# A change to a kernel

A Trainium2 kernel in raw Bass. Each change is traced through the code before it is run; then its result is given, and at the end why.

## The inputs

From the reference program:

~~~python
kernel_name = 'mk_vit_tower_d1_tok_img256_r4_ecae91'
~~~

The reference program's inputs, by name, type and shape:

~~~text
x: float32 [32, 64, 64, 1]
L0_tok_p_w: float32 [3, 32]
L0_tok_p_b: float32 [32]
L0_tok_fw1: float32 [4, 32, 32, 12, 12, 2]
L0_tok_fw2: float32 [4, 32, 32, 12, 12, 2]
L0_tok_w_w: float32 [4, 32, 32]
L0_tok_w_b: float32 [4, 32]
L0_tok_bn_g: float32 [4, 32]
L0_tok_bn_b: float32 [4, 32]
L0_tok_q_w: float32 [32, 1]
L0_tok_q_b: float32 [1]
L0_attn_W_qkv: float32 [192, 64]
L0_attn_b_qkv: float32 [192]
L0_attn_kln_w: float32 [16, 1, 4]
L0_attn_kln_b: float32 [16, 1, 4]
L0_attn_vln_w: float32 [16, 1, 4]
L0_attn_vln_b: float32 [16, 1, 4]
L0_attn_W_proj: float32 [64, 64]
L0_attn_b_proj: float32 [64]
L0_ffn_Wr: float32 [64, 64]
L0_ffn_br: float32 [64]
L0_ffn_W1: float32 [64, 64, 128]
L0_ffn_b1: float32 [64, 128]
L0_ffn_W2: float32 [64, 128, 64]
L0_ffn_b2: float32 [64, 64]
~~~

## The kernel

This version passes the check below. Parts that the changes do not touch are left out, as marked.

~~~python
import concourse.bass as bass
from concourse import mybir
from contextlib import ExitStack
import numpy as np
B, S, CH, LAYERS = 32, 64, 32, 4
QG, JN = 4, 8
KX, KY = 24, 12
KG = KX // QG
GM = KG * KY * 2
NPIX = S * S
CW = 512
NC = NPIX // CW
YF = KY * 2
XB = 4
EPS = 1e-5
# ... lines 16 to 21 left out
def constants():
# ... lines 23 to 64 left out
    mask = np.kron(np.eye(16), np.ones((4, 4))) / S
# ... lines 66 to 68 left out
    out = dict(tri=tri, pid=pid, fxs=fxs.reshape(128, 128), fyw=fyw.reshape(128, 64), txs=txs.reshape(128, 256), tyx=tyx.reshape(128, 128),
               ident=np.eye(128), avg=avg, grid=grid, mask=mask, iota=iota,
               f1=f1.reshape(128, 96), f2=f2.reshape(128, 24), gs=gs.reshape(12, GM), tyl=tyl.reshape(128, 128), txl=txl.reshape(128, 256))
    return {k: np.ascontiguousarray(v.astype(np.float32)) for k, v in out.items()}
def vit_tower(nc, x, lift_w, fw, w_w, scales, q_w, q_b, W_qkv, b_qkv, kln_w, kln_b, vln_w, vln_b,
              W_proj, b_proj, Wr, br, w_first, w_two, w_one, b2, c_tri, c_pid, c_fxs, c_fyw, c_txs, c_tyx, c_ident, c_avg, c_grid, c_mask, c_iota,
# ... lines 75 to 80 left out
    with ctx:
        def sb(name, shape, dt=fp32):
            return ctx.enter_context(nc.sbuf_tensor(name, shape, dt))
        def sem(name):
            return ctx.enter_context(nc.semaphore(name))
        big = sb("big", [128, JN, NPIX])
# ... lines 87 to 116 left out
        def tail(n, rows=128):
            pos[0] += n
            return flat[0:rows, pos[0] - n:pos[0]]
        TT = 16
        res = tail(1024)
        xn, xc, sq = tail(1024), tail(2048), tail(2048)
        red, red2, red3 = tail(512), tail(512), tail(512)
        kv = tail(2048)
        xt, rt = tail(2048, 65), tail(2048, 65)
        qt, kvm, ct = tail(2048, 64), tail(2048, 64), tail(2048, 64)
        gl, lg, comb = tail(1024), tail(1024), tail(1024)
        mx, ixf, gate = tail(128), tail(128), tail(64)
        acc = tail(1024)
        first, second, chosen = tail(1024), tail(1024), tail(512).bitcast(bf16)
        pos_ = xc[:, 0:1024]
        ntile, base = tail(64), tail(64)
# ... lines 133 to 138 stand in the diff
        yg = tail(1024).rearrange("p (s n) -> p s n", s=4)
        ysel = [gl, lg]
        assert pos[0] <= JN * NPIX
        wpos = [0]
# ... lines 143 to 149 stand in the diff
        w1_all = [pool_[:, 13312 + n * 128:13440 + n * 128] for n in range(EXPERTS // 2)]
        w2_all += [modes[:, 1024 + n * 65:1088 + n * 65] for n in range(SLOT_TILES - EXPERTS)]
        w1_all += [modes[:, 3104 + n * 128:3232 + n * 128] for n in range((SLOT_TILES - EXPERTS) // 2)]
        w12 = modes[:, 1024:3104].rearrange("p (n c) -> p n c", c=65)
        b1_first = modes[:, 5152:5216]
# ... lines 155 to 157 left out
        tri16 = tailw(64, 128).bitcast(bf16)
        wmean = tailw(32, 65)
# ... lines 160 to 182 left out
        PA, PB, PC, PD = [[p[:, 0:512], p[:, 512:1024]] for p in pairs]
# ... lines 184 to 211 left out
        tail_in, ones_set, tail_chain = sem("tail_in"), sem("ones_set"), sem("tail_chain")
        pixels_sent, res_in = [sem("pixels_sent0"), sem("pixels_sent1")], sem("res_in")
        xn_ready, xt_full, xt_ready = sem("xn_ready"), sem("xt_full"), sem("xt_ready")
        var_ready, std_ready, sq_ready = sem("var_ready"), sem("std_ready"), sem("sq_ready")
        kv_full, q_full, qt_ready, kv_taken, kv_ready = (sem("kv_full"), sem("q_full"), sem("qt_ready"),
# ... lines 217 to 223 stand in the diff
        texf_ready, texr_full, texp_ready, slot_ready = (sem("texf_ready"), sem("texr_full"), sem("texp_ready"),
                                                         sem("slot_ready"))
        scattered, scattered_rest = sem("scattered"), sem("scattered_rest")
        first_sent, wd_in = sem("first_sent"), [sem(f"wd_in{s}") for s in range((SLOT_TILES - EXPERTS) // 4)]
        xg_in, yg_out = [sem(f"xg_in{s}") for s in range(XG)], [sem(f"yg_out{s}") for s in range(4)]
# ... lines 229 to 244 left out
        def _(sp):
# ... lines 246 to 253 left out
            sp.dma_start(liftr, lift_w[0:1, :].broadcast_to([24, CH])).then_inc(first_in, 16)
            sp.dma_start(ident[:, :], c_ident).then_inc(first_in, 16)
            sp.wait_ge(zeroed, 4)
            for g in range(QG):
                r = slice(g * CH, (g + 1) * CH)
# ... lines 259 to 265 left out
            def pixels(p, s):
# ... lines 267 to 273 left out
                for k in range(2):
                    for a in range(2):
                        for b in range(2):
                            c, r = s * 4 + k * 2 + b, (a * 2 + b) * 32
                            dst = pix[:, s, k * 512:(k + 1) * 512].rearrange("p (h n) -> p h n", h=2)
                            sp.dma_start(dst[r:r + 4], xv[2 * p + a, c]).then_inc(pix_in[s], 16)
                            if p == 0:
                                sp.dma_start(dst[r + 4:r + 7], gv[c]).then_inc(pix_in[s], 16)
            for i in range(4):
                load_weights(0, i)
            for q in range(QG):
                r = slice(q * CH, (q + 1) * CH)
# ... lines 286 to 291 left out
            for dst, src in ((fxs, c_fxs), (fyw, c_fyw), (txs, c_txs), (tyx, c_tyx), (avg, c_avg)):
                sp.dma_start(dst[:, :], src).then_inc(consts_in, 16)
            sp.dma_start(qb[:, :], q_b.rearrange("(a c) -> a c", a=1).broadcast_to([128, 1])).then_inc(consts_in, 16)
# ... lines 295 to 321 left out
            sp.dma_start(wlt, w_last).then_inc(low_in, 16)
            sp.dma_start(tyl, c_tyl).then_inc(low_in, 16)
            sp.wait_ge(v_full, 5)
            sp.dma_start(txl, c_txl).then_inc(low_in, 16)
# ... lines 326 to 332 stand in the diff
                sp.dma_start(lnwb[:, n * 64:(n + 1) * 64],
                             src.rearrange("h (a o) d -> a (h o d)", a=1).broadcast_to([128, 64])).then_inc(tail_in, 16)
            pv = pixels_out.rearrange("(q j) (h r n) -> r q j h n", q=QG, h=2, r=4)
            for j in range(JN):
                sp.wait_ge(b_free, B0 + LAYERS * BL - BF + j * 2 + 4)
                for r in range(4):
                    sp.dma_start(pv[r][:, j], proj[r * 32:r * 32 + QG, j, :, :]).then_inc(pixels_sent[j // 4], 16)
            for h in range(2):
                sp.wait_ge(pixels_sent[h], 256)
# ... lines 342 to 347 stand in the diff
            sp.dma_start(b1_first, w_first[:, 8192:8256]).then_inc(first_sent, 16)
            def tokens(g):
                src = slots_x[g * 512:(g + 1) * 512, :].rearrange("(k p) n -> p k n", k=4)
                sp.dma_start(xg[:, g % XG, :].rearrange("p (k n) -> p k n", k=4), src).then_inc(xg_in[g % XG], 16)
# ... lines 352 to 355 left out
            def further(n):
                r, e = slice((n % 2) * 64, (n % 2 + 1) * 64), bass.ds(es[n], 1)
# ... lines 358 to 378 left out
        def _(pool):
# ... lines 380 to 391 left out
            pool.memset(big[:, 0, 0:nz], 0.0).then_inc(zeroed, 1)
            pool.wait_ge(zeroed, 5)
            for h in range(2):
                pool.dma_start(slots_x[h * SLOT_TILES * 64:(h + 1) * SLOT_TILES * 64, :].rearrange("(p r) n -> p (r n)", p=128),
# ... lines 396 to 402 stand in the diff
                pool.memset(dst, value).then_inc(ones_set, 1)
# ... lines 404 to 409 stand in the diff
                                            None).then_inc(scattered if k * TT + t < NMOST else scattered_rest, 16)
            for g in range(GROUPS):
                pool.wait_ge(yg_ready, g + 1)
                pool.dma_start(slots_y[g * 512:(g + 1) * 512, :].rearrange("(k p) n -> p k n", k=4),
# ... lines 414 to 417 left out
            for part, count in enumerate(PARTS):
                for _ in range(count):
                    for k in range(2):
                        pool.indirect_dma_start(ysel[k][:, t * 64:(t + 1) * 64], None, slots_y,
                                                bass.IndirectOffsetOnAxis(ap=slot[:, k * TT + t:k * TT + t + 1],
# ... lines 423 to 425 left out
        def _(act):
# ... lines 427 to 429 left out
            def forward(l):
                for n in range(JN * 4):
                    v = big[:, n // 4, (n % 4) * 1024:(n % 4 + 1) * 1024]
                    act.activation(v, v, ACT.Relu, bias=bn[:, 9:10], scale=bn[:, 8:9]).then_inc(v_ready, 1)
            def negate(l):
                for i in range(STEPS):
                    act.wait_ge(w_in[i % 4], (2 * l + 1 + i // 4 if i % 4 < 2 else l + 1) * 16)
                    w = wslot[i % 4].rearrange("p (m r o) -> p m r o", m=24, r=2)[:, :, 0, :]
                    act.activation(w, w, ACT.Copy, scale=bn[:, 14:15]).then_inc(w_ready, 1)
            def inverse(l):
                def u_out(p, c, a):
                    full, free, P = ((c_full, c_free, PC), (d_full, d_free, PD))[a]
                    act.wait_ge(full, C0 + l * CL + p * NC + c + 1)
                    dst = big[:, 2 * p + a, :].rearrange("p (h k n) -> p k h n", h=2, k=NC)[:, c]
                    act.activation(dst, P[c % 2].rearrange("p (h n) -> p h n", h=2), ACT.Identity,
# ... lines 445 to 460 left out
            def negate_last(i):
# ... lines 462 to 466 left out
                act.activation(w, w, ACT.Copy, scale=bn[:, 14:15]).then_inc(w_ready, 1)
            def mixed_out(k):
                y = vlow[k].rearrange("p (b n) -> p b n", n=32)
                for v in range(2):
                    o = (k % 3) * 1024 + v * 512
                    act.wait_ge(v_taken, 2 * k + v + 1)
                    act.activation(y[:, :, v * 12:v * 12 + 12], banks[:, o:o + 384].rearrange("p (x b) -> p b x", b=B),
                                   ACT.Copy).then_inc(v_copied, 1)
# ... lines 475 to 485 left out
            for j in range(0, JN):
                for h in range(2):
                    act.wait_ge(v_free, j * NC + h * 4 + 8)
                    act.activation(proj[:, j, h, :], PB[h][:, :], ACT.Identity, bias=qbias[:, 0:1]).then_inc(b_free, 1)
            def deviation(n, scale, bias):
                act.wait_ge(var_ready, n)
                act.activation(red3[:, 0:bias], red2[:, 0:bias], ACT.Sqrt, scale=scale).then_inc(std_ready, 1)
            def xt_out(n):
                for b in range(4):
                    act.wait_ge(xt_full, n * 4 + b + 1)
                    act.activation(xt[0:64, b * 512:(b + 1) * 512], (PB + PC)[b][0:64, :], ACT.Copy).then_inc(xt_ready, 1)
# ... lines 497 to 518 stand in the diff
                act.wait_ge(xg_turned, g + 1)
                if g > 1:
                    act.wait_ge(hid_full, g - 1)
                act.activation(xgt[:, g % 2, :], PA[g % 2][:, 0:256], ACT.Copy).then_inc(xgt_ready, 1)
            def units(g):
# ... lines 524 to 526 left out
                for k in (0, 2):
                    done = act.activation(hid[:, g % 2, k * 128:(k + 1) * 128], (PB, PD)[g % 2][0][:, k * 64:k * 64 + 128],
# ... lines 529 to 542 left out
        def _(dve):
            for s, n in ((a_free, 2), (b_free, 2), (c_free, 2), (d_free, 2), (v_free, 4)):
                dve.sem_inc(s, n)
            def forward(l):
                a0, b0 = A0 + l * AL, B0 + l * BL
                last = l == LAYERS - 2
                def turn(j, i):
# ... lines 550 to 555 left out
                def rows_out(j):
# ... lines 557 to 567 left out
                    dve.sem_inc(dx_ready, 1)
                def spectra_out(j):
# ... lines 570 to 572 left out
                    src = P[:, :].rearrange("p (h n) -> p h n", h=2)[:, :, 0:384].rearrange("p h (m c) -> p m h c", c=16)
                    dst = spec.rearrange("p k x (j q) -> p j q k x", q=QG)[:, j]
                    if not last:
                        dst = spec.rearrange("p k x (j g s i) -> p j s g i k x", g=2, s=2, i=2)[:, j // 2, j % 2]
                    dve.transpose(dst, src).then_inc(free, 1)
                for j in range(JN + 2):
                    for i in range(4 if j < JN else 0):
                        turn(j, i)
# ... lines 581 to 584 left out
            def mixing(l):
                dve.tensor_copy(cur[:, :], params[:, l, :]).then_inc(cur_ready, 1)
                for n, base in ((1, 1024), (0, 2560)):
                    dve.wait_ge(m_full, 2 * l + 1)
                    P = banks[:, base:base + 1536]
                    src = bass.AP(P.tensor, P.offset, [P.ap[0], [1, 64], [512, 2], [64, 16]])
                    dve.transpose(ysp[:, n].rearrange("p r c b -> p (r c) b"), src).then_inc(m_free, 1)
                dve.wait_ge(m_full, 2 * l + 2)
                for h in range(2):
                    for r in range(2):
                        P = banks[:, r * 32 + h * 16:r * 32 + h * 16 + 1024]
                        src = bass.AP(P.tensor, P.offset, [P.ap[0], [1, 16], [512, 2], [64, 16]])
                        dve.transpose(ysp[:, 2, r, h * 16:(h + 1) * 16, :], src).then_inc(m_free, 1)
            def inverse(l):
                def turn(p, h):
# ... lines 600 to 603 left out
                    P = banks[:, 2048:4096] if p == 0 and h == 0 else banks[:, 0:2048]
                    src = P.rearrange("p (g k n) -> p n k g", g=QG, k=8)
                    dst = zt[:, p % 2].rearrange("p x (q c) -> p c q x", q=QG)[:, h * 16:(h + 1) * 16]
                    dve.transpose(dst, src).then_inc(z_free, 1)
                def take(p, c, a):
                    dve.wait_ge((c_free, d_free)[a], C0 + l * CL + p * NC + c + 3)
                    src = big[:, 2 * p + a, :].rearrange("p (h k n) -> p k h n", h=2, k=NC)[:, c]
                    dve.bn_stats(stats[:, (2 * p + a) * NC + c, :], src).then_inc(stat_done, 1)
                turn(0, 0)
                turn(0, 1)
                for p in range(JN // 2):
                    for c in range(NC):
                        take(p, c, 0)
                        take(p, c, 1)
                        if c in (2, 5) and p < JN // 2 - 1:
                            turn(p + 1, c // 3)
            def norm(l):
                n = [0]
                def step(ins):
                    n[0] += 1
                    ins.then_inc(bn_chain, 1)
                    dve.wait_ge(bn_chain, l * 5 + n[0])
                dve.wait_ge(stat_done, (l + 1) * JN * NC)
                dve.sem_inc(dve_past, 1)
                dve.bn_aggr(bn[:, 0:2], stats[:, :, :]).then_inc(bn_mm, 1)
                dve.wait_ge(bn_mm, l * 4 + 2)
                step(dve.tensor_tensor(bn[:, 3:4], bn[:, 0:1], PD[0][:, 0:1], ALU.subtract))
# ... lines 631 to 633 left out
                dve.tensor_scalar(bn[:, 4:5], PD[1][:, 1:2], EPS, None, ALU.add).then_inc(bn_sq, 1)
                dve.wait_ge(bn_sq, 2 * l + 2)
                step(dve.reciprocal(bn[:, 6:7], bn[:, 5:6]))
                step(dve.tensor_tensor(bn[:, 8:9], bn[:, 6:7], cur[:, 129:130], ALU.mult))
                step(dve.scalar_tensor_tensor(bn[:, 9:10], bn[:, 2:3], bn[:, 8:9], cur[:, 130:131], ALU.mult, ALU.add))
                dve.sem_inc(bn_done, 1)
            dve.wait_ge(first_in, NFIRST)
            dve.tensor_tensor(lsel.rearrange("p (m c) -> p m c", m=24), liftr.unsqueeze(1).to_broadcast([24, 24, CH]),
                              ident[0:24, 0:24].unsqueeze(2).to_broadcast([24, 24, CH]), ALU.mult).then_inc(lsel_ready, 1)
            for n, (P, full, free, k) in enumerate(((PA, a_full, a_free, 0), (PA, a_full, a_free, 1),
                                                    (PB, b_full, b_free, 0), (PB, b_full, b_free, 1))):
                dve.wait_ge(full, k + 1)
                dst = xk.rearrange("p (f n a) -> p f n a", f=2 * KX, n=B // 2)[:, :, n * 4:(n + 1) * 4, :]
                dve.tensor_copy(dst, P[k][0:64, 0:384].rearrange("p (n f a) -> p f n a", n=4, f=2 * KX)).then_inc(free, 1)
            dve.wait_ge(d_full, 1)
            dve.tensor_copy(gsum, PD[0][:, 0:GM]).then_inc(d_free, 1)
            for h in range(2):
                dve.wait_ge(c_full, h + 1)
                dve.tensor_copy(xsp[:, h * 384:(h + 1) * 384], PC[h][0:24, 0:384]).then_inc(c_free, 1)
            dve.wait_ge(d_free, 3)
            for k in range(6):
                full, free, P = ((a_full, a_free, pairs[0]), (b_full, b_free, pairs[1]))[k % 2]
                dve.wait_ge(full, 2 + k // 2 + 1)
                src = P[:, :].rearrange("p (h n) -> p h n", h=2)[:, :, 0:384].rearrange("p h (x b) -> p h x b", b=B)
                g = gsum[:, k * KX:(k + 1) * KX].rearrange("p (h x) -> p h x", h=2).unsqueeze(3).to_broadcast([128, 2, 12, B])
                dve.tensor_tensor(spec[:, k, 0:KX, :].rearrange("p (h x) b -> p h x b", h=2), src, g, ALU.add).then_inc(free, 1)
# ... lines 660 to 662 left out
            dve.sem_inc(lmix_ready, 1)
# ... lines 664 to 686 left out
            for g in range(QG):
                r = slice(g * 32, (g + 1) * 32)
# ... lines 689 to 706 left out
            def line_sums():
                dve.wait_ge(v_copied, 2)
                then(dve.tensor_tensor(y0, vlow[0][0:64].rearrange("p (b n) -> p n b", n=32)[:, 0:KX, :], first_x, ALU.subtract))
# ... lines 710 to 717 left out
            def second_moment(dst, stat, tmp):
                then(dve.bn_aggr(spare[:, 368 + tmp:370 + tmp], stat))
                then(dve.scalar_tensor_tensor(col[dst], col[tmp], col[tmp], col[tmp + 1], ALU.mult, ALU.add))
# ... lines 721 to 723 left out
            dve.tensor_tensor(gw.rearrange("p (g o) -> p g o", g=QG), PD[1][0:32, 64:192].rearrange("p (g o) -> p g o", g=QG),
                              cur[0:32, 0:32].unsqueeze(1).to_broadcast([32, QG, 32]), ALU.mult).then_inc(t1_taken, 1)
# ... lines 726 to 738 left out
            then(dve.tensor_scalar(bn[:, 3:4], bn[:, 3:4], EPS, None, ALU.add))
# ... lines 740 to 742 left out
            then(dve.tensor_tensor(col[7], col[7], col[6], ALU.subtract))
# ... lines 744 to 756 left out
            then(dve.reciprocal(bn[:, 6:7], bn[:, 5:6]))
# ... lines 758 to 761 left out
            then(dve.tensor_tensor(bn[:, 9:10], cur[:, 130:131], bn[:, 7:8], ALU.subtract))
# ... lines 763 to 766 left out
            dve.tensor_copy(shift, bn[:, 9:10].to_broadcast([128, 128])).then_inc(q_prep, 1)
            dve.sem_inc(bn_done, 1)
# ... lines 769 to 772 left out
            dve.transpose(turned_p[:, 1024:1536], PC[0]).then_inc(p1_turned, 1)
            dve.wait_ge(p1_turned, 2)
            for r in range(2):
                src = turned_p.rearrange("p (k j m) -> p j m k", k=6, m=32)[:, :, r:r + 3:2]
                dve.tensor_copy(xlow[:, :, r, :].rearrange("p j (h k) -> p j h k", h=2), src).then_inc(p1_ready, 1)
# ... lines 778 to 781 left out
            def step(ins):
                n[0] += 1
                ins.then_inc(tail_chain, 1)
                dve.wait_ge(tail_chain, n[0])
            def spread(a, k):
# ... lines 787 to 797 stand in the diff
                step(dve.tensor_tensor(c, grouped(src, 64), spread(red[:, 0:TT], 64), ALU.subtract))
                step(dve.tensor_tensor(w, c, c, ALU.mult))
                step(dve.tensor_reduce(red2[:, 0:TT], w, mybir.AxisListType.X, ALU.add))
# ... lines 801 to 808 stand in the diff
            step(dve.tensor_scalar(wmean, wmean, 0.25, None, ALU.mult))
            step(dve.tensor_tensor(w4, w4, spread(wmean, 4), ALU.subtract))
            dve.wait_ge(res_in, 128)
            dve.wait_ge(low_full, 1)
# ... lines 813 to 856 stand in the diff
                for t in range(b * 8, b * 8 + 8):
                    top = dve.max_index(ixs[:, t * 8:t * 8 + 8], mx[:, t * 8:t * 8 + 8], lg[:, t * 64:t * 64 + 64])
                step(top)
            step(dve.tensor_copy(ixf, ixs[:, :]))
            m8, i8 = grouped(mx, 8), grouped(ixf, 8)
            it = iota.unsqueeze(1).to_broadcast([128, TT, 64])
            f3, s3, c3 = grouped(first, 64), grouped(second, 64), grouped(comb, 64)
            step(dve.tensor_tensor(f3, it, i8[:, :, 0:1].to_broadcast([128, TT, 64]), ALU.is_equal))
            step(dve.tensor_tensor(s3, it, i8[:, :, 1:2].to_broadcast([128, TT, 64]), ALU.is_equal))
            step(dve.tensor_tensor(chosen, first, second, ALU.add))
            dve.sem_inc(chosen_ready, 1)
            step(dve.tensor_tensor(gate[:, 0:16], m8[:, :, 1], m8[:, :, 0], ALU.subtract))
            dve.sem_inc(dif_ready, 1)
            step(dve.tensor_scalar(ixf, ixf, 128.0, None, ALU.mult))
            e8 = grouped(ixf, 8)
            dve.wait_ge(ones_set, 5)
            dve.wait_ge(tot_full, 1)
            step(dve.tensor_scalar(base, PC[0][:, 0:64], 1.0 / 128, -0.50390625, ALU.mult, ALU.add))
            step(dve.tensor_scalar(base, base, 12582912.0, None, ALU.add))
            step(dve.tensor_scalar(ntile, base, -12582912.0, 0.0, ALU.add, ALU.max))
            step(dve.tensor_copy(run[0][:, 64:128], ntile))
            for k in range(6):
                a, b = run[k % 2], run[(k + 1) % 2]
                step(dve.tensor_tensor(b[:, 64:128], a[:, 64:128], a[:, 64 - 2 ** k:128 - 2 ** k], ALU.add))
            ends = run[0][:, 64:128]
            step(dve.tensor_tensor(base, ends, ntile, ALU.subtract))
            step(dve.tensor_tensor(base, base, iota, ALU.subtract))
            step(dve.tensor_scalar(base, base, 128.0, float((EXPERTS - 1) * 128), ALU.mult, ALU.add))
            dve.wait_ge(pos_full, 1)
            step(dve.scalar_tensor_tensor(grouped(sq[:, 0:1024], 64), grouped(pairs[1], 64), 128.0,
                                          base.unsqueeze(1).to_broadcast([128, TT, 64]), ALU.is_ge, ALU.mult))
            step(dve.tensor_tensor(pos_, pairs[1], sq[:, 0:1024], ALU.add))
            for n_, hot in enumerate((first, second)):
                step(dve.tensor_tensor(sq[:, 0:1024], pos_, hot, ALU.mult))
                s_ = slice(n_ * TT, (n_ + 1) * TT)
                step(dve.tensor_reduce(slotf[:, s_], grouped(sq[:, 0:1024], 64), mybir.AxisListType.X, ALU.add))
                step(dve.tensor_tensor(slotf[:, s_], slotf[:, s_], e8[:, :, n_], ALU.add))
                dve.tensor_copy(slot[:, s_], slotf[:, s_]).then_inc(slot_ready, 1)
            step(dve.tensor_scalar(sq[:, 0:64], ends, pid[:, 0:1], None, ALU.is_le))
            step(dve.tensor_reduce(texf, sq[:, 0:64], mybir.AxisListType.X, ALU.add))
            step(dve.tensor_scalar(texf, texf, float(EXPERTS - 1), None, ALU.min))
            dve.sem_inc(texf_ready, 1)
# ... lines 899 to 902 left out
            step(dve.reciprocal(gate[:, 48:64], gate[:, 32:48]))
            step(dve.tensor_tensor(gate[:, 32:48], gate[:, 16:32], gate[:, 48:64], ALU.mult))
            step(dve.tensor_tensor(f3, f3, spread(gate[:, 48:64], 64), ALU.mult))
            step(dve.tensor_tensor(s3, s3, spread(gate[:, 32:48], 64), ALU.mult))
            step(dve.tensor_tensor(comb, first, second, ALU.add))
            dve.sem_inc(comb_ready, 1)
            def units(g):
# ... lines 910 to 912 left out
                for k in (1, 3):
                    done = dve.tensor_scalar(hid[:, g % 2, k * 128:(k + 1) * 128], (PB, PD)[g % 2][1][:, k * 64 - 64:k * 64 + 64],
                                             b1_all[4 * g + k], 0.0, ALU.add, ALU.max)
                done.then_inc(odd_ready, 1)
            def outputs(g):
# ... lines 918 to 920 left out
                dve.tensor_copy(yg[:, g % 4, :], PC[g % 2][:, 0:256]).then_inc(yg_ready, 1)
# ... lines 922 to 929 left out
            for b in range(4):
                dve.wait_ge(ct_full, b + 1)
                dve.tensor_copy(ct[:, b * 512:(b + 1) * 512], (PB + PC)[b][0:64, :]).then_inc(ct_ready, 1)
            for b in range(2):
                dve.wait_ge(bias_full, b + 1)
                s_ = slice(b * 512, (b + 1) * 512)
                step(dve.tensor_tensor(acc[:, s_], PD[b][:, :], res[:, s_], ALU.add))
            t = 0
            for part, count in enumerate(PARTS):
                s_, t0 = slice(t * 64, (t + count) * 64), t
                dve.wait_ge(gathered[part], count * 32)
                for k, g0 in ((0, 48), (1, 32)):
                    y = grouped(ysel[k][:, s_], 64)
                    step(dve.tensor_tensor(y, y, spread(gate[:, g0 + t0:g0 + t0 + count], 64), ALU.mult))
                    step(dve.tensor_tensor(acc[:, s_], acc[:, s_], ysel[k][:, s_], ALU.add))
                dve.sem_inc(sum_ready, 1)
                t += count
        @block.tensor
        def _(pe):
            pe.wait_ge(images_in, 5 * 16)
            for n in range(B // 2):
                P, full = ((PA, a_full), (PB, b_full))[n // 8]
# ... lines 952 to 958 left out
            for h in range(2):
                for a in range(2):
                    o = a * KX * B + h * 384
                    mm = pe.matmul(PC[h][0:24, 0:384], f2[:, a, :], xk[:, o:o + 384], start=(a == 0), stop=(a == 1))
# ... lines 963 to 965 left out
            for k in range(6):
                full, free, P = ((a_full, a_free, PA), (b_full, b_free, PB))[k % 2]
# ... lines 968 to 976 left out
            def forward(l):
                fa, fb, fc, fd = A0 + l * AL, B0 + l * BL, C0 + l * CL + CI, D0 + l * CL + CI
                single = l == LAYERS - 2
                def gram_of(j):
                    for i in range(4):
                        pe.wait_ge(vt_ready, (l * JN + j) * 4 + i + 1)
                        for k in range(16):
                            o, m = (i % 2) * 1024 + k * 64, slice((k % 2) * 64, (k % 2 + 1) * 64)
# ... lines 985 to 989 left out
                def rows(j):
# ... lines 991 to 993 left out
                    for h in range(2):
                        for g in range(4):
                            src = vt[:, (2 * j + g % 2) % 3, :].rearrange("p (x h c) -> p h x c", x=32, h=2)
                            for q in range(QG):
                                r, m = slice(q * 32, (q + 1) * 32), slice(g * 32, (g + 1) * 32)
                                c = slice((g // 2) * 16, (g // 2 + 1) * 16)
                                last = pe.matmul((PA + PB)[q][m, :], fyw[r, h * 32:(h + 1) * 32], src[r, h, :, c],
# ... lines 1001 to 1004 left out
                def columns(j):
                    full, free, P, base = ((c_full, c_free, PC, fc), (d_full, d_free, PD, fd))[0 if single else j % 2]
                    pe.wait_ge(dx_ready, l * JN + j + 1)
                    pe.wait_ge(free, base + (j if single else j // 2) + 2)
                    for r in range(2):
                        for k in range(2):
                            for c in range(2):
                                m = slice(c * 64, (c + 1) * 64)
                                src = dx[m, :, :, r * 16 + k * 6:r * 16 + k * 6 + 6].rearrange("p q c f -> p q f c")
                                last = pe.matmul(P[c][k * 64:(k + 1) * 64, 0:384], fxs[m, r * 64:(r + 1) * 64], src,
# ... lines 1015 to 1055 left out
            def inverse(l, first):
                base = C0 + l * CL
                def spread(p, h):
                    if p > 0:
                        pe.wait_ge(z_free, l * JN + 2 * p + h)
                    out_banks = PC + PD if p == 0 and h == 0 else PA + PB
                    for t in range(2):
                        for r in range(2):
                            for a in range(2):
                                for g in range(QG):
                                    m, j = slice(g * 32, (g + 1) * 32), 2 * p + a
                                    o = out_banks[g][a * 64:(a + 1) * 64, t * 192:(t + 1) * 192]
                                    last = pe.matmul(o, txs[m, r * 128 + t * 64:r * 128 + t * 64 + 64],
                                                     ysp[m, :, r, h * 16:(h + 1) * 16, j * 4:j * 4 + 4], start=(r == 0), stop=(r == 1))
                    last.then_inc(z_full, 1)
                def conv(p, c):
                    pe.wait_ge(c_free, base + p * NC + c + 1)
                    pe.wait_ge(d_free, base + p * NC + c + 1)
                    for s in range(2):
                        for g in range(2):
                            r, m = slice(g * 64, (g + 1) * 64), slice(s * 64, (s + 1) * 64)
                            src = big[r, 2 * p + s, :].rearrange("p (h k n) -> p k h n", h=2, k=NC)[:, c]
                            pe.matmul((PC, PD)[g][c % 2][m, :], cur[r, r], src, start=True, stop=False)
                def lift(p, c):
                    pe.wait_ge(pix_in[c // 4], (p + 2) * 128)
                    b, o = c % 2, (c // 2 % 2) * 512
                    for a in range(2):
                        pe.wait_ge((c_free, d_free)[a], base + p * NC + c + 1)
                        r = slice((a * 2 + b) * 32, (a * 2 + b + 1) * 32)
                        pe.matmul((PC, PD)[a][b][:, :], lmix[r, :], pix[r, c // 4, o:o + 512], start=True, stop=False)
                def rows(p, c):
                    pe.wait_ge(z_free, l * JN + 2 * p + 2)
                    for k in range(4):
                        for a in range(2):
                            full, P = ((c_full, PC), (d_full, PD))[a]
                            m = slice(a * 64, (a + 1) * 64)
# ... lines 1092 to 1099 left out
                spread(0, 0)
                pe.wait_ge(m_free, 6 * l + 6)
                spread(0, 1)
                pe.wait_ge(z_free, l * JN + 1)
                for p in range(JN // 2):
                    for c in range(NC):
# ... lines 1106 to 1110 left out
                        if c in (2, 5) and p < JN // 2 - 1:
                            spread(p + 1, c // 3)
# ... lines 1113 to 1136 left out
            def mixed(k):
# ... lines 1138 to 1143 left out
                for t in range(2):
                    if t == 1:
                        pe.wait_ge(m_turn, k + 1)
                    for x_ in range(12):
                        for h in range(2):
                            r, v = slice(h * 64, (h + 1) * 64), (t + h) % 2
# ... lines 1150 to 1184 left out
            for k in range(6):
                for q in range(QG):
                    s_ = spec[:, k].rearrange("p x (j q) -> p q j x", q=QG)[:, q]
                    last = pe.matmul(low_part(k, q), minus_p, s_, start=False, stop=(k % 2 == 1))
            last.then_inc(p1_full, 1)
            pe.matmul(PD[0][:, 402:403], shift, qcol[:, 0:1], start=True, stop=True).then_inc(q_prep, 1)
            for j in range(JN):
                for c in range(NC):
# ... lines 1193 to 1195 left out
                    pe.matmul(PB[c // 4][r:r + 32, :], qscaled[:, :], big[:, j, c * CW:(c + 1) * CW], start=True,
                              stop=True).then_inc(v_free, 1)
            pe.wait_ge(p1_ready, 2)
            for j in range(JN):
                for r in range(2):
                    for q in range(QG):
                        m, o = slice(q * 32, (q + 1) * 32), (4 + q) * 512 + (j // 4) * 128
# ... lines 1203 to 1207 left out
            for h in range(2):
                for x2 in range(2):
                    for t in range(2):
                        for q in range(QG):
                            for i in range(4):
                                r, o = slice(i * 32, i * 32 + KY), i * 512 + h * 128 + x2 * 64
# ... lines 1214 to 1218 left out
            def keep_busy(n, bank):
                for _ in range(n):
                    pe.matmul(bank[:, 256:512], marks_bf[:, 0:128], marks_bf[:, 0:256], start=True, stop=True)
            def tokens_to_columns(src, banks_, full):
                for t in range(TT):
                    last = pe.transpose(banks_[t // 4][0:64, (t % 4) * 128:(t % 4 + 1) * 128], src[:, t * 64:(t + 1) * 64],
# ... lines 1225 to 1248 stand in the diff
                for j in range(h * 4, h * 4 + 4):
                    for x2 in range(2):
                        for q in range(QG):
                            r, o = slice(q * 32, (q + 1) * 32), (j * 2 + x2) * 128
                            last = pe.matmul((PA + PB)[q][0:64, j * 64:(j + 1) * 64], kv[r, o:o + 64],
                                             kv[r, o + 64:o + 128], start=(x2 == 0), stop=(x2 == 1))
# ... lines 1255 to 1270 stand in the diff
                last = pe.matmul(PA[t // 8][:, (t % 8) * 64:(t % 8 + 1) * 64], rt[:, t * 128:(t + 1) * 128], wproj[:, :],
# ... lines 1272 to 1284 stand in the diff
            keep_busy(64, PD[1])
            pe.wait_ge(chosen_ready, 1)
            pe.wait_ge(ones_set, 5)
            for t in range(TT):
                last = pe.matmul(PC[0][:, 0:64], ones_m[:, :], chosen[:, t * 64:(t + 1) * 64], start=(t == 0), stop=(t == TT - 1))
            last.then_inc(tot_full, 1)
            for b in range(2):
                pe.matmul(PB[b][:, :], tri16[:, :], chosen[:, b * 512:(b + 1) * 512], start=True, stop=False)
            for s in range(TT - 1):
                for b in range(2):
                    lo = max(s + 1, 8 * b)
                    n = 8 * b + 8 - lo
                    if n > 0:
                        earlier = chosen[:, s * 64:(s + 1) * 64].unsqueeze(1).to_broadcast([128, n, 64])
                        last = pe.matmul(PB[b][:, (lo - 8 * b) * 64:512], ones_m[:, :], earlier, start=False, stop=(s == 8 * b + 6))
            last.then_inc(pos_full, 1)
            pe.wait_ge(texf_ready, 1)
            pe.matmul(PD[0][0:1, 0:128], texf[:, 0:1], ident[:, :], start=True, stop=True).then_inc(texr_full, 1)
            def turn(g):
                if g > 1:
                    pe.wait_ge(xgt_ready, g - 1)
                    keep_busy(2, PA[g % 2])
                pe.wait_ge(xg_in[g % XG], g // XG * 16 + 16)
                for k in range(2):
                    last = pe.transpose(PA[g % 2][:, k * 128:(k + 1) * 128], xg[:, g % XG, k * 128:(k + 1) * 128], ident[:, :])
                last.then_inc(xg_turned, 1)
            def hidden(g):
# ... lines 1312 to 1317 left out
                for k in range(4):
                    r, o = slice((k % 2) * 64, (k % 2 + 1) * 64), slice(k // 2 * 128, (k // 2 + 1) * 128)
                    last = pe.matmul((PB, PD)[g % 2][k % 2][:, o], w1_all[2 * g + k // 2][r, :], xgt[r, g % 2, o], start=True,
                                     stop=True)
                last.then_inc(hid_full, 1)
            def outputs(g):
# ... lines 1324 to 1327 left out
                for k in range(4):
                    last = pe.matmul(PC[g % 2][:, k * 64:(k + 1) * 64], hid[:, g % 2, k * 128:(k + 1) * 128], w2_all[4 * g + k],
# ... lines 1330 to 1333 left out
            keep_busy(44, PA[0])
            pe.wait_ge(scattered_rest, (32 - NMOST) * 16)
            keep_busy(12, PA[0])
            turn(0)
            turn(1)
            hidden(0)
            for g in range(GROUPS):
                if g + 2 < GROUPS:
                    turn(g + 2)
# ... lines 1343 to 1347 left out
            tokens_to_columns(comb, PB + PC, ct_full)
            pe.wait_ge(ct_ready, 4)
            for t in range(TT):
# ... lines 1351 to 1420 left out
~~~

## The check

Each version is built for the chip and then run in the instruction-level simulator with its race detector on. The run must end, and the outputs must be finite and agree with the reference within bounds. A version can fail by a data race, a semaphore race, a deadlock, NaN or inf, wrong values, a read of memory that it has not written, or a refusal by the build. The simulator fills memory that was never written with NaN and refuses most reads of bytes that still belong to an earlier tile. The race detector takes semaphore waits and drains, with what follows from them, as order. Queue order serves between TensorE's matmuls and transposes, except in the row-tile case below; on another engine it does not order a compute instruction's write after an earlier compute instruction's read, whatever the distance. It also counts as data races, when nothing orders them, two engines on one PSUM bank and 32-partition quadrant, reads included; two matmuls from different row tiles of one tiling mode into one bank and quadrant; and two Pool instructions in which different Q7 cores both read or both write the same 16 partitions, the cores being counted from each operand's start partition. A wait on an engine's compute instruction covers its earlier compute instructions. Most reads of SBUF or PSUM bytes last written under another tensor's name are refused, padding included.

## Change 1, to the kernel above

~~~diff
--- before.py
+++ after.py
@@ -133,6 +133,7 @@
         run = [tail(128), tail(128)]
         slotf, texf = tail(32), tail(1)
         ones_m = tail(64).bitcast(bf16)
+        brb, wrc, mean64 = tail(64), tail(64, 64), tail(64, 64)
         xg = modes[:, 5632:7680].rearrange("p (s n) -> p s n", s=XG)
         xgt = tail(512).rearrange("p (s n) -> p s n", s=2)
         hid = tail(1024).rearrange("p (s n) -> p s n", s=2)
@@ -143,7 +144,7 @@
         def tailw(n, rows):
             wpos[0] += n
             return modes[0:rows, wpos[0] - n:wpos[0]]
-        wqkv, wproj, wroute = tailw(192, 65), tailw(64, 65), tailw(64, 65)
+        wqkv, wproj, wroute = tailw(192, 65), tailw(64, 65), tailw(64, 64)
         b2all, mask, iota, lnwb = tailw(64, 64), tailw(64, 64), tailw(64, 128), tailw(256, 128)
         tri, pid = tailw(128, 128), tailw(1, 128)
         w2_all = [pool_[:, 9216 + n * 64:9280 + n * 64] for n in range(EXPERTS)]
@@ -217,7 +218,9 @@
                                                          sem("kv_taken"), sem("kv_ready"))
         kvm_full, kvm_ready, att_full, rt_ready = sem("kvm_full"), sem("kvm_ready"), sem("att_full"), sem("rt_ready")
         proj_full, gelu_ready, lg_full = sem("proj_full"), sem("gelu_ready"), sem("lg_full")
-        lg_ready, pos_full = sem("lg_ready"), sem("pos_full")
+        pos_full = sem("pos_full")
+        res_ready, rstd_ready, xn2_ready = sem("res_ready"), sem("rstd_ready"), sem("xn2_ready")
+        mean_full, centred, br_in = sem("mean_full"), sem("centred"), sem("br_in")
         dif_ready, exp_ready, comb_ready = sem("dif_ready"), sem("exp_ready"), sem("comb_ready")
         ct_full, ct_ready, bias_full = sem("ct_full"), sem("ct_ready"), sem("bias_full")
         slots_zeroed, chosen_ready, tot_full = sem("slots_zeroed"), sem("chosen_ready"), sem("tot_full")
@@ -326,7 +329,7 @@
             sp.wait_ge(bn_done, LAYERS)
             for dst, src in ((wqkv[0:64, :], W_qkv), (wqkv[64:65, :], b_qkv.rearrange("(a n) -> a n", a=1)),
                              (wproj[0:64, :], W_proj), (wproj[64:65, :], b_proj.rearrange("(a n) -> a n", a=1)),
-                             (wroute[0:64, :], Wr), (wroute[64:65, :], br.rearrange("(a n) -> a n", a=1)),
+                             (wroute[0:64, :], Wr),
                              (b2all, b2), (mask, c_mask), (iota, c_iota), (tri, c_tri), (pid, c_pid)):
                 sp.dma_start(dst, src).then_inc(tail_in, 16)
             for n, src in enumerate((kln_w, vln_w, kln_b, vln_b)):
@@ -342,6 +345,7 @@
                 for q in range(QG):
                     sp.dma_start(res[q * 32:(q + 1) * 32, h * 512:(h + 1) * 512].rearrange("p (j n) -> p j n", j=4),
                                  pixels_out[q * JN + h * 4:q * JN + h * 4 + 4].rearrange("j (xp n) -> xp j n", xp=32)).then_inc(res_in, 16)
+            sp.dma_start(brb, br.rearrange("(a n) -> a n", a=1).broadcast_to([128, 64])).then_inc(br_in, 16)
             sp.wait_ge(low_full, 1)
             for n in range(4):
                 sp.dma_start(pool_[:, 9216 + n * 2048:11264 + n * 2048], w_first[:, n * 2048:(n + 1) * 2048]).then_inc(first_sent, 16)
@@ -396,7 +400,7 @@
                                big[:, 0, 0:nz]).then_inc(slots_zeroed, 16)
             for h in range(2):
                 pool.wait_ge(pixels_sent[h], 256)
-            fills = ((xt[64:65, :], 1.0), (rt[64:65, :], 1.0), (ones_m[:, :], 1.0), (run[0][:, 0:64], 0.0), (run[1][:, 0:64], 0.0))
+            fills = ((xt[64:65, :], 1.0), (rt[64:65, :], 1.0), (ones_m[:, :], 1.0), (run[0][:, 0:64], 0.0), (run[1][:, 0:64], 0.0), (mean64, 1.0 / 64))
             for n, (dst, value) in enumerate(fills):
                 if n:
                     pool.wait_ge(ones_set, n)
@@ -404,6 +408,7 @@
             pool.wait_ge(slots_zeroed, 32)
             for k in range(2):
                 pool.wait_ge(slot_ready, k + 1)
+                pool.wait_ge(xn2_ready, TT)
                 for t in range(TT):
                     pool.indirect_dma_start(slots_x, bass.IndirectOffsetOnAxis(ap=slot[:, k * TT + t:k * TT + t + 1], axis=0),
                                             xn[:, t * 64:(t + 1) * 64],
@@ -497,22 +502,23 @@
             deviation(1, 1.0, TT)
             xt_out(0)
             for b in range(4):
-                act.wait_ge(kv_taken, b + 1)
-                act.activation(sq[:, b * 512:(b + 1) * 512], xc[:, b * 512:(b + 1) * 512], ACT.Square).then_inc(sq_ready, 1)
+                act.wait_ge(kv_full, b + 1)
+                act.activation(sq[:, b * 512:(b + 1) * 512], (PA + PB)[b][:, :], ACT.Square).then_inc(sq_ready, 1)
+            deviation(2, 1.0 / 3, 512)
             for b in range(4):
                 act.wait_ge(q_full, b + 1)
                 act.activation(qt[:, b * 512:(b + 1) * 512], (PC + PD)[b][0:64, :], ACT.Copy).then_inc(qt_ready, 1)
-            deviation(2, 1.0 / 3, 512)
             act.preload_act_table(ACT.Gelu)
             for b in range(2):
                 act.wait_ge(proj_full, b + 1)
                 act.activation(gl[:, b * 512:(b + 1) * 512], PA[b][:, :], ACT.Gelu).then_inc(gelu_ready, 1)
             act.preload_act_table(ACT.Sqrt)
+            xt_out(1)
             deviation(3, 1.0, TT)
-            xt_out(1)
-            for b in range(2):
-                act.wait_ge(lg_full, b + 1)
-                act.activation(lg[:, b * 512:(b + 1) * 512], PA[b][:, :], ACT.Copy).then_inc(lg_ready, 1)
+            act.wait_ge(rstd_ready, 1)
+            for t in range(TT):
+                act.activation(xn[:, t * 64:(t + 1) * 64], xc[:, t * 64:(t + 1) * 64], ACT.Copy,
+                               scale=red3[:, t:t + 1]).then_inc(xn2_ready, 1)
             act.wait_ge(dif_ready, 1)
             act.activation(gate[:, 16:32], gate[:, 0:16], ACT.Exp).then_inc(exp_ready, 1)
             def turned(g):
@@ -787,11 +793,7 @@
                 return a.unsqueeze(2).to_broadcast([a.shape[0], a.shape[1], k])
             def grouped(a, k):
                 return a.rearrange("p (g k) -> p g k", k=k)
-            def over_deviation(dst, groups, k):
-                step(dve.reciprocal(red3[:, 0:groups], red3[:, 0:groups]))
-                step(dve.tensor_tensor(grouped(dst, k), grouped(xc[:, 0:groups * k], k), spread(red3[:, 0:groups], k),
-                                       ALU.mult))
-            def normalise(src, dst, turn):
+            def moments(src, turn):
                 c, w = grouped(xc[:, 0:1024], 64), grouped(sq[:, 0:1024], 64)
                 step(dve.tensor_reduce(red[:, 0:TT], grouped(src, 64), mybir.AxisListType.X, ALU.add))
                 step(dve.tensor_scalar(red[:, 0:TT], red[:, 0:TT], 1.0 / 64, None, ALU.mult))
@@ -801,8 +803,8 @@
                 step(dve.tensor_scalar(red2[:, 0:TT], red2[:, 0:TT], 1.0 / 64, EPS, ALU.mult, ALU.add))
                 dve.sem_inc(var_ready, 1)
                 dve.wait_ge(std_ready, turn)
-                over_deviation(dst, TT, 64)
-            dve.wait_ge(tail_in, 15 * 16)
+                step(dve.reciprocal(red3[:, 0:TT], red3[:, 0:TT]))
+            dve.wait_ge(tail_in, 14 * 16)
             step(dve.tensor_copy(tri16[:, :], tri[:, :]))
             w4 = grouped(wqkv[:, 64:192], 4)
             step(dve.tensor_reduce(wmean, w4, mybir.AxisListType.X, ALU.add))
@@ -813,44 +815,59 @@
             r4 = res.rearrange("p (h l n) -> p l h n", h=2, l=4)
             step(dve.tensor_tensor(r4, r4, banks[:, 0:2048].rearrange("p (l n) -> p l n", l=4)[:, :, 0:256]
                                    .rearrange("p l (h n) -> p l h n", h=2), ALU.add))
-            normalise(res, xn, 1)
+            moments(res, 1)
+            step(dve.tensor_tensor(grouped(xn, 64), grouped(xc[:, 0:1024], 64), spread(red3[:, 0:TT], 64), ALU.mult))
             dve.sem_inc(xn_ready, 1)
-            for b in range(4):
-                dve.wait_ge(kv_full, b + 1)
-                dve.tensor_copy(xc[:, b * 512:(b + 1) * 512], (PA + PB)[b][:, :]).then_inc(kv_taken, 1)
+            dve.wait_ge(mean_full, 1)
+            dve.tensor_tensor(wrc, wroute[0:64, :], PD[0][0:64, 0:64], ALU.subtract).then_inc(centred, 1)
+            def weighted(b):
+                w_ = lnwb[:, 0:128].unsqueeze(1).to_broadcast([128, 4, 128])
+                dve.tensor_tensor(grouped(xc[:, b * 512:(b + 1) * 512], 128), grouped((PA + PB)[b][:, :], 128), w_,
+                                  ALU.mult).then_inc(kv_taken, 1)
             for b in range(4):
                 dve.wait_ge(sq_ready, b + 1)
+                if b > 0:
+                    weighted(b - 1)
                 step(dve.tensor_reduce(red2[:, b * 128:(b + 1) * 128], grouped(sq[:, b * 512:(b + 1) * 512], 4),
                                        mybir.AxisListType.X, ALU.add))
             dve.sem_inc(var_ready, 1)
+            weighted(3)
+            dve.wait_ge(kv_taken, 4)
             dve.wait_ge(std_ready, 2)
-            step(dve.tensor_scalar(red3[:, 0:512], red3[:, 0:512], EPS, None, ALU.add))
             kv3 = kv.rearrange("p (t n) -> p t n", t=TT)
             for h in range(2):
                 s_, r = slice(h * 1024, (h + 1) * 1024), red3[:, h * 256:(h + 1) * 256]
+                step(dve.tensor_scalar(r, r, EPS, None, ALU.add))
                 step(dve.reciprocal(r, r))
                 step(dve.tensor_tensor(grouped(kv[:, s_], 4), grouped(xc[:, s_], 4), spread(r, 4), ALU.mult))
-                for n0_, op in ((0, ALU.mult), (1, ALU.add)):
-                    wb = lnwb[:, n0_ * 128:(n0_ + 1) * 128].unsqueeze(1).to_broadcast([128, TT // 2, 128])
-                    half = kv3[:, h * TT // 2:(h + 1) * TT // 2]
-                    step(dve.tensor_tensor(half, half, wb, op))
+                b_ = lnwb[:, 128:256].unsqueeze(1).to_broadcast([128, TT // 2, 128])
+                half = kv3[:, h * TT // 2:(h + 1) * TT // 2]
+                step(dve.tensor_tensor(half, half, b_, ALU.add))
                 dve.sem_inc(kv_ready, 1)
             for q in range(QG):
                 dve.wait_ge(kvm_full, q + 1)
-                step(dve.tensor_tensor(grouped(kvm[:, q * 512:(q + 1) * 512], 64), grouped((PA + PB)[q][0:64, :], 64),
-                                       mask.unsqueeze(1).to_broadcast([64, JN, 64]), ALU.mult))
-            dve.sem_inc(kvm_ready, 1)
+                dve.tensor_tensor(grouped(kvm[:, q * 512:(q + 1) * 512], 64), grouped((PA + PB)[q][0:64, :], 64),
+                                  mask.unsqueeze(1).to_broadcast([64, JN, 64]), ALU.mult).then_inc(kvm_ready, 1)
             for b in range(4):
                 dve.wait_ge(att_full, b + 1)
                 dve.tensor_tensor(rt[0:64, b * 512:(b + 1) * 512], (PC + PD)[b][0:64, :], xt[0:64, b * 512:(b + 1) * 512],
                                   ALU.add).then_inc(rt_ready, 1)
             step(dve.tensor_tensor(res, res, xn, ALU.add))
-            dve.wait_ge(gelu_ready, 2)
-            step(dve.tensor_tensor(res, res, gl, ALU.add))
-            normalise(res, xn, 3)
-            dve.sem_inc(xn_ready, 1)
             for b in range(2):
-                dve.wait_ge(lg_ready, b + 1)
+                dve.wait_ge(gelu_ready, b + 1)
+                s_ = slice(b * 512, (b + 1) * 512)
+                dve.tensor_tensor(res[:, s_], res[:, s_], gl[:, s_], ALU.add).then_inc(res_ready, 1)
+            dve.wait_ge(res_ready, 2)
+            moments(res, 3)
+            dve.sem_inc(rstd_ready, 1)
+            dve.wait_ge(br_in, 16)
+            for b in range(2):
+                dve.wait_ge(lg_full, b + 1)
+                s_ = slice(b * 512, (b + 1) * 512)
+                step(dve.tensor_tensor(grouped(lg[:, s_], 64), grouped(PA[b][:, :], 64), spread(red3[:, b * 8:b * 8 + 8], 64),
+                                       ALU.mult))
+                step(dve.tensor_tensor(grouped(lg[:, s_], 64), grouped(lg[:, s_], 64),
+                                       brb.unsqueeze(1).to_broadcast([128, 8, 64]), ALU.add))
                 for t in range(b * 8, b * 8 + 8):
                     top = dve.max(mx[:, t * 8:t * 8 + 8], lg[:, t * 64:t * 64 + 64])
                 step(top)
@@ -1225,24 +1242,25 @@
                                         ident[:, :])
                     if t % 4 == 3:
                         last.then_inc(full, 1)
-            keep_busy(48, PD[1])
+            keep_busy(84, PD[1])
+            pe.wait_ge(tail_in, 14 * 16)
+            pe.wait_ge(ones_set, 6)
+            pe.matmul(PD[0][0:64, 0:64], mean64, wroute[0:64, :], start=True, stop=True).then_inc(mean_full, 1)
             pe.wait_ge(xn_ready, 1)
             tokens_to_columns(xn, PB + PC, xt_full)
-            pe.wait_ge(tail_in, 15 * 16)
-            pe.wait_ge(ones_set, 2)
-            pe.wait_ge(xt_ready, 4)
             for t in range(TT):
+                if t % 4 == 0:
+                    pe.wait_ge(xt_ready, (t // 4) + 1 if t < 8 else 4)
                 last = pe.matmul((PA + PB)[t // 4][:, (t % 4) * 128:(t % 4 + 1) * 128], xt[:, t * 128:(t + 1) * 128],
                                  wqkv[:, 64:192], start=True, stop=True)
                 if t % 4 == 3:
                     last.then_inc(kv_full, 1)
+            pe.wait_ge(centred, 1)
             for b in range(4):
                 pe.matmul((PC + PD)[b][0:64, :], wqkv[:, 0:64], xt[:, b * 512:(b + 1) * 512], start=True,
                           stop=True).then_inc(q_full, 1)
             pe.wait_ge(kv_taken, 1)
-            keep_busy(24, PA[0])
-            pe.wait_ge(sq_ready, 4)
-            keep_busy(40, PA[0])
+            keep_busy(64, PA[0])
             pe.wait_ge(kv_taken, 4)
             for h in range(2):
                 pe.wait_ge(kv_ready, h + 1)
@@ -1255,16 +1273,15 @@
                             if j == JN - 1 and x2 == 1:
                                 last.then_inc(kvm_full, 1)
             pe.wait_ge(qt_ready, 4)
-            keep_busy(16, PD[1])
-            pe.wait_ge(kvm_ready, 1)
-            for j in range(JN):
-                for q in range(QG):
+            for q in range(QG):
+                pe.wait_ge(kvm_ready, q + 1)
+                for j in range(JN):
                     qv = qt[:, j * 256:(j + 1) * 256].rearrange("p (x n) -> p x n", x=2)[:, :, q * 32:(q + 1) * 32]
                     o = (PC + PD)[j // 2][0:64, (j % 2) * 256:(j % 2 + 1) * 256]
                     last = pe.matmul(o.rearrange("p (x n) -> p x n", x=2)[:, :, q * 32:(q + 1) * 32],
                                      kvm[:, q * 512 + j * 64:q * 512 + (j + 1) * 64], qv, start=True, stop=True)
-                if j % 2 == 1:
-                    last.then_inc(att_full, 1)
+                    if q == QG - 1 and j % 2 == 1:
+                        last.then_inc(att_full, 1)
             for t in range(TT):
                 if t % 4 == 0:
                     pe.wait_ge(rt_ready, t // 4 + 1)
@@ -1272,13 +1289,12 @@
                                  start=True, stop=True)
                 if t % 8 == 7:
                     last.then_inc(proj_full, 1)
-            pe.wait_ge(gelu_ready, 2)
-            keep_busy(60, PD[1])
-            pe.wait_ge(xn_ready, 2)
-            tokens_to_columns(xn, PB + PC, xt_full)
-            pe.wait_ge(xt_ready, 8)
+            pe.wait_ge(res_ready, 2)
+            tokens_to_columns(res, PB + PC, xt_full)
             for t in range(TT):
-                last = pe.matmul(PA[t // 8][:, (t % 8) * 64:(t % 8 + 1) * 64], xt[:, t * 128:(t + 1) * 128], wroute[:, :],
+                if t % 4 == 0:
+                    pe.wait_ge(xt_ready, 4 + t // 4 + 1)
+                last = pe.matmul(PA[t // 8][:, (t % 8) * 64:(t % 8 + 1) * 64], xt[0:64, t * 128:(t + 1) * 128], wrc,
                                  start=True, stop=True)
                 if t % 8 == 7:
                     last.then_inc(lg_full, 1)
~~~

### Trace

1. The hunks, in order.
- Tail: `brb` (64 columns, 128 rows), `wrc` and `mean64` (64 columns, 64 rows) come out of `big`; `xgt`, `hid` and `yg` shift by 192 columns.
- `wroute` drops from 65 rows to 64, same columns.
- Semaphores: `lg_ready` goes; `res_ready`, `rstd_ready`, `xn2_ready`, `mean_full`, `centred`, `br_in` arrive.
- SP: the `br` load into `wroute[64:65]` goes; `brb` is loaded with `br_in`.
- Pool: a sixth fill, `mean64`; scatters wait for `xn2_ready` at 16.
- ACT: squares read `(PA + PB)[b]`; `deviation(2)` moves before the `qt` copies; `xt_out(1)` moves before `deviation(3)`; 16 scaled copies write `xn` from `xc` and `red3`; the `lg` copies go.
- DVE: `normalise` becomes `moments`; `wrc`, `weighted(b)`, per-bank `kvm_ready`, split `res` add, logits scaled from PSUM.
- PE: the mean matmul into `PD[0]`, finer `xt_ready` waits, `q`-outer attention, transposes of `res`, router matmuls with `wrc`.

2. Counts. SP increments `tail_in` for wqkv 2, wproj 2, wroute 1, five constants and four `lnwb` parts: 14 DMAs. Both waits use `14 * 16`. `brb` has its own semaphore. Pool fills run n = 0..5, so `ones_set` reaches 6, as PE's first wait asks; the later waits for 5 also hold. These match.

3. Space and ownership. The printed tail calls sum to 30177 columns with the new 192, against `JN * NPIX` = 32768; the starting `pos` is left out, and growth is 768 bytes per partition. `brb` is issued after both `pixels_sent` waits, the second following `proj` copies that follow PE's last reads of `big`. Pool takes the same waits before `mean64`. All lie in tensor `big`, so the name is constant.

4. Mean matmul. `pe.wait_ge(tail_in, 14 * 16)` and `ones_set` 6 cover both operands. The output is `PD[0][0:64, 0:64]`, K = 64. DVE meanwhile reads banks 0..3, a different set. DVE reads `PD[0]` after `mean_full`, and PE rewrites it for `q` only after `centred`. Each column of `wrc` then sums to zero, so `res @ wrc` equals the centred product. It closes.

5. KV matmuls. t = 0 waits `xt_ready` 1, t = 4 waits 2, t = 8 waits 4. Tokens 0..7 write `PA`, whose last reader was the `r4` add, before `xn_ready`. Tokens 8..15 write `PB`, which ACT has finished by `xt_ready` 4. `xt` row 64 is filled by `ones_set` 6.

6. Can ACT's squares and `weighted` meet in one bank? The PSUM page of the Trainium skill counts two engines on one bank and quadrant as a collision even for reads. At b = 1 DVE has `sq_ready` 2 and reads bank 0, while ACT may be on bank 2. At b = 3 DVE reads bank 2 after `sq_ready` 4. `weighted(3)` also follows `sq_ready` 4. No meeting. `keep_busy(64, PA[0])` follows `kv_taken` 1, hence square 0 and `weighted(0)`. `dve.wait_ge(kv_taken, 4)` orders DVE's own `xc` writes before the reads.

7. KV values. `lnwb[:, 0:128]` holds `kln_w` and `vln_w`, `128:256` the biases. Multiplying by the weight before the reciprocal changes only rounding. `deviation(2)` needs `var_ready` 2, which needs only `sq_ready` 4, already issued on ACT. No cycle with `qt`.

8. Attention. PE needs `kvm_ready` q + 1 before reading chunk q; DVE increments four times. Every matmul is a lone start and stop on disjoint columns, so cleared bits do not lose data. `att_full` fires at q = 3, j = 1, 3, 5, 7, when bank j // 2 is complete in all four column groups. `qt_ready` 4 frees `PC` and `PD`. Closed.

9. `res`. The `xn` add is chained; each half waits for `gelu_ready` and increments `res_ready`; both DVE and PE wait for 2. PE's transposes write `PB` and `PC`: DVE's reads of them ended by `kvm_ready` 4 and `rt_ready` 4. ACT overwrites `xt` after `xt_full` 5, which follows `res_ready` 2 and so DVE's last `xt` read. The router matmul into `PA` waits for `xt_ready` 5, later on ACT than both Gelu reads. Closed.

10. ACT's scaled copies. Writer: `act.activation(xn[...], xc[:, t * 64:(t + 1) * 64], ...)` for t = 0..15, after `rstd_ready` 1. That orders the `xc` and `red3` values before the reads. Earlier `xn` readers, PE's transposes and DVE's `res + xn`, are also ordered. Pool's scatter waits for 16. Read-after-write is sound.

11. Who next writes `xc`, and is that write behind these reads? `pos_ = xc[:, 0:1024]`, the exact 1024 columns that ACT reads. DVE writes it in `step(dve.tensor_tensor(pos_, pairs[1], sq[:, 0:1024], ALU.add))`. DVE's waits between `rstd_ready` and there are: `br_in` 16, `lg_full` 1 and 2, its own `tail_chain`, `ones_set` 5, `tot_full` 1, `pos_full` 1.
- `lg_full`: PE behind `xt_ready` 8. ACT gives those in `xt_out(1)`, which stands before `deviation(3)` and the scaled copies, so it covers none of them.
- `tot_full` and `pos_full`: PE behind `chosen_ready` (DVE) and `ones_set` (Pool fills, before any `xn2_ready` wait).
- `br_in`: an SP load, with no wait on ACT's copies.
- `std_ready` 3 is older than the copies.
`xn2_ready` is awaited by Pool alone, and DVE waits for no scatter before `pos_`. `exp_ready`, which ACT gives after the copies, is not awaited anywhere in the printed run from the router to `pos_`; the only left-out DVE lines nearby come after `texf_ready`. PE is printed whole from the router to `pos_full`.

12. Could that path close through the old structure? Formerly `xc` was read only by DVE in `over_deviation`, chained. Now ACT reads it with no release back to DVE. The engines are independent, as the overview of the Trainium skill says, and only semaphores order them. DVE's many steps in between make corrupted values unlikely, but duration is not order. The ACT reads at t = 0..15 and the DVE write are unordered on every schedule.

13. Remaining places. `red3` is read by both engines and not rewritten in the printed lines. `lg` comes from `PA[b]` after `lg_full`, while PE is in the other bank. Logits are scaled by token, `red3[:, b * 8:b * 8 + 8]`, then `brb` is added: shapes 8 × 64. The scaled `xn` is the same value as before. Nothing here fails earlier.

14. Weighing. Counts, banks, values and waits hold up to the router. The single fault is the write-after-read on `xc[:, 0:1024]`, ACT's 16 copies against DVE's `pos_`. It does not depend on timing for a detector that works from waits. The forecast is a data race in SBUF.

Verdict before the run: it fails with a data race (chance of passing: 5 in 100).

### Result

The version failed with a data race.

~~~text
RaceCondition: Single-core race (core 0)
WRITE(big) without proper synchronization with prior op READ(big) which is Activation instruction #366, but this WRITE is only synchronized with Activation instructions through #365.
Prior Instruction I-1916 : ACT Activation wait:S[rstd_ready]>=1 out=[dt.float32@big_set+1024:[[32768, 128], [1, 64]]] in=[dt.float32@big_set+2048:[[32768, 128], [1, 64]], 0, dt.float32@big_set+7168:[[32768, 128], [1, 1]], 0] func=ActivationFunctionType.Copy  update:S[xn2_ready]++1
Current Instruction I-3503 : DVE TensorTensor wait:S[tail_chain]>=61 out=[dt.float32@big_set+2048:[[32768, 128], [1, 1024]]] in=[dt.float32@banks_set+1024:[[4096, 128], [1, 1024]], dt.float32@big_set+4096:[[32768, 128], [1, 1024]]] op=AluOpType.add  update:S[tail_chain]++1
~~~

## Trying a fix

Step 11 found this fault: Activation #366, I-1916, reads `xc` at `big` 2048 for t = 0, and DVE's I-3503 writes `pos_` there, synchronized only through #365. The repair makes DVE await all sixteen `xn2_ready` increments before `pos_`.

~~~diff
--- before.py
+++ after.py
@@ -901,4 +901,5 @@
             step(dve.tensor_scalar(base, base, 128.0, float((EXPERTS - 1) * 128), ALU.mult, ALU.add))
             dve.wait_ge(pos_full, 1)
+            dve.wait_ge(xn2_ready, TT)
             step(dve.scalar_tensor_tensor(grouped(sq[:, 0:1024], 64), grouped(pairs[1], 64), 128.0,
                                           base.unsqueeze(1).to_broadcast([128, TT, 64]), ALU.is_ge, ALU.mult))
~~~

`xn2_ready` reaches 16 only when all of ACT's copies are done, so `pos_` then follows every read of `xc`. The copies need only `rstd_ready`, which DVE gives earlier, so the wait adds no cycle. No count or space changes. The remaining risk is a later fault that this race hid, in the left-out lines or in router choices changed by rounding; the printed lines show none. Chance of passing: 89 in 100.

The patched version passed the check.

The pass confirms that the race is gone and that no fault behind it stops the check; the patched version was not run on a chip. The patch cures the fault and undoes no line of the change. It gives up a little overlap: the `ALU.is_ge` step into `sq`, which touches no `xc`, now also waits for ACT's copies. The same wait would also serve one step later, just before the step that writes `pos_`, and a wait for `exp_ready` there would serve as well, since ACT gives it after the copies.

## Why change 1 failed

The deciding rule is that a write after another engine's read needs a semaphore path; the overview of the Trainium skill calls unsynchronised access to the same memory a real hazard. Before the change, DVE's own multiply in `over_deviation` was the last reader of `xc`, and `tail_chain` kept it ahead of `pos_`.

A chip has no such order either: a late copy would put scaled position values into `xn` instead of tokens, and Pool would scatter them. DVE's many steps before `pos_` may hide that, but they do not order it (not run).

The trace in hindsight. The forecast was right, by the right cause. Step 11 decided it: it found `pos_` over the same 1024 columns and showed that no DVE wait covers the copies.

Step 12 is false where it says "Formerly `xc` was read only by DVE in `over_deviation`". The removed ACT lines read it too, `act.activation(sq[...], xc[...], ACT.Square)`, and `sq_ready` released those reads to DVE. Only the last reader before `pos_` was DVE alone.

The counts hold on recount: 14 loads, 6 fills, and 30177 printed tail columns. The message's offset 2048 for `xc` puts the tail's start at 0, which step 3 had left open. Step 11 set the left-out DVE lines after `texf_ready` aside by their place. The pass of the patched version supports the remaining closings, for the simulator only.

To carry over. When work on a buffer moves to another engine, find the next write to those bytes under every alias, here `pos_` over `xc`, and check that its engine waits, directly or through other engines, for something that the new reader's engine signals on a compute instruction or a drain at or after those reads, or behind its own wait for them; a wait on a third engine, here Pool, gives the writer nothing unless the writer in turn waits for something that engine does after its wait.
